# A change to a kernel

A Trainium2 kernel in raw Bass. Each change is traced through the code before it is run; then its result is given, and at the end why.

## The inputs

From the reference program:

~~~python
kernel_name = 'mk_adaln_d2_jaxref_r8_3ee3b4'
~~~

The reference program's inputs, by name, type and shape:

~~~text
L0_attn_x: float32 [1, 2048, 256]
L0_attn_Wq: float32 [256, 256]
L0_attn_bq: float32 [256]
L0_attn_Wk: float32 [256, 256]
L0_attn_bk: float32 [256]
L0_attn_Wv: float32 [256, 256]
L0_attn_bv: float32 [256]
L0_ffn_router_w: float32 [8, 256]
L0_ffn_gate_w: float32 [8, 256, 176]
L0_ffn_up_w: float32 [8, 256, 176]
L0_ffn_down_w: float32 [8, 176, 256]
L0_ffn_s_gate_w: float32 [256, 352]
L0_ffn_s_gate_b: float32 [352]
L0_ffn_s_up_w: float32 [256, 352]
L0_ffn_s_up_b: float32 [352]
L0_ffn_s_down_w: float32 [352, 256]
L0_ffn_s_down_b: float32 [256]
L0_c: float32 [1, 256]
L0_wmod: float32 [256, 1536]
L1_attn_A_l: float32 [32, 32]
L1_attn_r_l: float32 [1]
L1_attn_B_l: float32 [32, 32]
L1_attn_C_l: float32 [32, 32]
L1_ffn_weight: float32 [256, 256]
L1_ffn_bias: float32 [256]
L1_c: float32 [1, 256]
L1_wmod: float32 [256, 1536]
~~~

## The kernel

This version passes the check below. Parts that the changes do not touch are left out, as marked.

~~~python
from contextlib import ExitStack
import concourse.bass as bass
import numpy as np
from concourse import mybir
F32 = mybir.dt.float32
BF16 = mybir.dt.bfloat16
F32R = mybir.dt.float32r
I32, U32 = mybir.dt.int32, mybir.dt.uint32
ALU = mybir.AluOpType
ACT = mybir.ActivationFunctionType
AX = mybir.AxisListType
P = 128
T, D = 2048, 256
KT = D // P
NT = T // P
CH = 512
NC = T // CH
TPC = CH // P
H, DH = 16, 16
G = 4
NG = H // G
NU = NC * NG
MT = T // P
HALF = 64
BLK = 3
KR = BLK * DH
NM = 2
Q_PART = (0, 0, 1)
K_PART = (0, 1, 0)
# ... lines 30 to 36 stand in the diff
IH = I // 2
GW = KT * 2 * I
ST = -(-SI // P)
S_ROWS = [min(P, SI - P * s) for s in range(ST)]
DX = 32
PARTS = ((0, NT - TPC), (NT - TPC, TPC))
TILES = [2 * n + E - 1 for _, n in PARTS]
TS = sum(TILES)
XB = 4
YB = 3
ZERO_TILES = 4
ZERO_DMAS = -(-TS // ZERO_TILES) + (TILES[0] % ZERO_TILES > 0)
GU_PIECES = ((0, 2), (2, 4), (4, 6), (6, E))
EPS = 1e-5
LEAD = 5
PROJECTIONS = [("k", 0), ("k", 1), ("q", 0), ("k", 2), ("k", 3), ("q", 1), ("q", 2), ("q", 3)]
ITEMS = [(which, c, ft) for which, c in PROJECTIONS for ft in range(KT)]
EASY = 10
# ... lines 55 to 61 stand in the diff
    ctx = ExitStack()
    base = -(-nc.sbuf_base // 64) * 64
    top = [base]
    def region(nbytes):
        at = top[0]
        top[0] += -(-nbytes // 32) * 32
        assert top[0] <= nc.sbuf_usable_end, top[0]
        return at
    def at(name, shape, dt, offset):
        return nc.alloc_sbuf_tensor_at(name, shape, dt, offset=offset)
    def new(name, shape, dt=F32):
        n = int(np.prod(shape[1:])) * (2 if dt == BF16 else 4)
        return at(name, shape, dt, region(n))
    with ctx:
        x = new("x", [P, NT, D])
        early = region(E * GW * 4)
        hT_reg, wv_reg, wq_reg = early, early + KT * T * 4, early + KT * T * 4 + (KT + 1) * D * 4
        ident = new("ident", [P, P])
        wv_sb = at("wv_sb", [P, KT, D], F32, wv_reg)
        bv_row = at("bv_row", [P, D], F32, wv_reg + KT * D * 4)
        wq_sb = at("wq_sb", [P, KT, D], F32, wq_reg)
        rows0 = new("rows0", [P, 6, D])
        GCA, GSA, GA, GB, MCB, MSB = range(6)
        mcol = [new(f"mcol{n}", [P, 12]) for n in range(2)]
        mv0, rs0 = new("mv0", [P, NT, 2]), new("rs0", [P, NT])
        mv1, rs1 = new("mv1", [P, TPC, 2]), new("rs1", [P, TPC])
        bn_st = new("bn_st", [P, TPC, 6])
        veps = new("veps", [P, TPC])
        m05 = new("m05", [P, TPC])
        c_col = [new(f"c_col{n}", [P, KT]) for n in range(2)]
# ... lines 92 to 100 stand in the diff
        bg, bu = new("bg", [P, ST]), new("bu", [P, ST])
        AT_sb, BT_sb, CT_sb = new("AT_sb", [DX, DX]), new("BT_sb", [DX, DX]), new("CT_sb", [DX, DX])
        r_col = new("r_col", [P, 1])
        k_reg = region(H * T * 2)
        q_reg = region(4 * G * CH * 2)
        qp_reg = region(KT * 3 * T * 2)
        p_reg = region(2 * G * CH * 4)
        e_reg = region(8192)
        v_reg = region(MT * H * VW * 4)
        hT = at("hT", [P, KT, T], F32, hT_reg)
        kst = at("kst", [P, HP, T], F32R, k_reg)
        qst = at("qst", [P, 4, GP, CH], F32R, q_reg)
        xh = at("xh", [P, 2, TPC, D], F32, q_reg)
        q32 = at("q32", [P, 2, CH], F32, q_reg + 8192)
        parts = at("parts", [P, SLOTS, 2, CH], F32R, qp_reg)
        prob = at("prob", [P, 2, G, CH], F32, p_reg)
        o_sb = at("o_sb", [P, CH], F32, e_reg)
        o_tm = at("o_tm", [P, TPC, G, VW], F32, e_reg + 2048)
        att_u = at("att_u", [P, TPC, G, DH], F32, e_reg + 4096)
        xt = at("xt", [P, D], F32, e_reg + 5120)
        ones = at("ones", [P, P], F32, e_reg + 6144)
        vp = at("vp", [P, NG, MT, G, VW], F32, v_reg)
# ... lines 123 to 171 left out
        for n, (home, (_, tiles)) in enumerate(zip((v2, v3 + 6144), PARTS)):
            small = [home]
            sorts.append(dict(
# ... lines 175 to 177 left out
                slot=little(f"slot{n}", [P, tiles, 2]),
# ... lines 179 to 200 left out
        alpha = new("alpha", [P, KT])
# ... lines 202 to 211 left out
        ps = ctx.enter_context(nc.psum_tensor("ps", [P, 8, CH], F32))
        names = {}
        def sem(name):
            names[name] = ctx.enter_context(nc.semaphore(name))
            return names[name]
        x_in_s = [sem(f"x_loaded{c}") for c in range(NC)]
        c0_in, mod_a, mrow_read, ones_s = sem("c0_in"), sem("mod_a"), sem("mrow_read"), sem("ones_s")
        mod_in, wqk_in, wv_in, small_in = sem("mod_in"), sem("wqk_in"), sem("wv_in"), sem("small_in")
        consts, bias0 = sem("consts"), sem("bias0")
        c_ready, cb_ready, mcol_ps, mrow_ps = sem("c_ready"), sem("cb_ready"), sem("mcol_ps"), sem("mrow_ps")
        mcol_ready, mrow_ready, rows_step = sem("mcol_ready"), sem("mrow_ready"), sem("rows_step")
        var_s, rs_s, xh_s = sem("var_s"), sem("rs_s"), sem("xh_s")
        tr_ps, hT_s = sem("tr_ps"), sem("hT_s")
        proj_ps, hi_s, q32_s, lo_s, lo2_s = (sem("proj_ps"), sem("hi_s"), sem("q32_s"), sem("lo_s"), sem("lo2_s"))
        slot_out = [sem(f"slot_out{n}") for n in range(SLOTS)]
        v_ps, v_s, vb_s, vconst = sem("v_ps"), sem("v_s"), sem("vb_s"), sem("vconst")
# ... lines 228 to 234 stand in the diff
        ffw_in = [sem(f"ffw_in{n}") for n in range(3)]
        l1_in, mod1_in = sem("l1_in"), sem("mod1_in")
        shared_s, down_s, gu_hi_s, gu_lo_s = sem("shared_s"), sem("down_s"), sem("gu_hi_s"), sem("gu_lo_s")
        tables_s, zero_s, zero_in = sem("tables_s"), sem("zero_s"), sem("zero_in")
        h_full_s, h_lo_s, htm_s = sem("h_full_s"), sem("h_lo_s"), sem("htm_s")
        lg_ps, rt, lg_s, exp_s, chosen_s = sem("lg_ps"), sem("rt"), sem("lg_s"), sem("exp_s"), sem("chosen_s")
        sort_ps, slot_s, owner_s = sem("sort_ps"), sem("slot_s"), sem("owner_s")
        placed = [sem(f"placed{n}") for n in range(len(PARTS))]
        g_ps, u_ps, sig_s, t_s = sem("g_ps"), sem("u_ps"), sem("sig_s"), sem("t_s")
        hid_hi_s, hid_lo_s, hid_used, y_read = sem("hid_hi_s"), sem("hid_lo_s"), sem("hid_used"), sem("y_read")
        xg_in = [sem(f"xg_in{n}") for n in range(XB)]
        tin_ps, th_s, tl_s, gu_ps, sgt_s, hdt_s = (sem("tin_ps"), sem("th_s"), sem("tl_s"), sem("gu_ps"), sem("sgt_s"),
                                                   sem("hdt_s"))
        ht_ps, hh_s, hl_s, d_ps, yv_s = sem("ht_ps"), sem("hh_s"), sem("hl_s"), sem("d_ps"), sem("yv_s")
# ... lines 249 to 286 left out
        def _(sp):
# ... lines 288 to 294 left out
            for b in range(2):
                for m in range(NM):
                    row = HALF * b + KR + m
                    sp.dma_start(kst[row:row + 1].bitcast(F32).rearrange("p h t -> p (h t)").rearrange("p (a b) -> p a b", a=P),
                                 ones[:]).then_inc(kst_one, 16)
            def load_k(g, sem_):
                for b in range(2):
                    for r in range(BLK):
                        row = HALF * b + DH * r
                        sp.dma_start(kst[row:row + DH, GP * g:GP * (g + 1), :].bitcast(F32),
                                     kd[K_PART[r]].rearrange("(h b d) n -> b d h n", b=2, d=DH)[b][:, GP * g:GP * (g + 1), :]
                                     ).then_inc(sem_, 16)
            def load_q(g, c):
                for b in range(2):
                    for r in range(BLK):
                        row = HALF * b + DH * r
                        sp.dma_start(qst[row:row + DH, g, :, :].bitcast(F32),
                                     qd[Q_PART[r]].rearrange("(h b d) n -> b d h n", b=2, d=DH)[b][
                                         :, GP * g:GP * (g + 1), bass.ts(c, CH)]).then_inc(q_in, 16)
            def store_max(slot):
# ... lines 315 to 322 stand in the diff
                sp.dma_start(sd_raw[:, 0:ST - 1, :], sd_w[0:P * (ST - 1), :].rearrange("(t p) d -> p t d", p=P)).then_inc(sem_, 16)
                sp.dma_start(sd_raw[0:S_ROWS[-1], ST - 1, :], sd_w[P * (ST - 1):SI, :]).then_inc(sem_, 16)
            def load_gate_up(sem_):
                for k in range(KT):
                    for n, experts in enumerate((gate_w, up_w)):
                        sp.dma_start(gu_raw[:, :, k, n, :],
                                     experts.rearrange("e (k p) i -> k p e i", p=P)[k]).then_inc(sem_, 16)
            def load_down(sem_):
                for n in range(2):
                    sp.dma_start(d_raw[:, :, n, :], down_w.rearrange("e (n i) d -> n i e d", n=2)[n]).then_inc(sem_, 16)
            def zero_slots(lo, hi):
                for n in range(len(TILES)):
                    a, b = max(lo - TILES[0] * n, 0), min(hi - TILES[0] * n, TILES[n])
# ... lines 336 to 363 left out
            store_items(EASY, max(n for which, n in FILL[:BEFORE] if which == "i") + 1)
            sp.wait_ge(nm_s, 1)
            store_max(0)
            store_items(min(n for which, n in FILL[BEFORE:] if which == "i"), len(ITEMS))
            sp.wait_ge(nm_in, 16 * MAX_LOADS)
            for v in range(2, G):
                load_q(v, 0)
                sp.wait_ge(q_in, 16 * LOADS * (v + 1))
                sp.wait_ge(nm_s, v)
                store_max(v - 1)
                sp.wait_ge(nm_in, 16 * MAX_LOADS * v)
            for v in range(G, NU):
                c, g = v // NG, v % NG
                if v == G:
                    stored(sp, range(len(ITEMS) - SLOTS, len(ITEMS)))
                sp.wait_ge(sc_ps, G * MT * (v - NG + 1))
                load_q(g, c)
                sp.wait_ge(q_in, 16 * LOADS * (v + 1))
                sp.wait_ge(nm_s, v)
                store_max((v - 1) % NG)
                sp.wait_ge(nm_in, 16 * MAX_LOADS * v)
                if v == G:
                    load_shared(ffw_in[0])
                    sp.wait_ge(vb_s, MT // 2)
                    load_gate_up(ffw_in[1])
                    sp.wait_ge(zero_s, 1)
                zero_slots(ZERO_TILES * (v - G), min(ZERO_TILES * (v - G + 1), TS))
                if v == NU - 1:
                    sp.wait_ge(sc_ps, G * MT * (NU - NG + 1))
                    load_down(ffw_in[2])
            sp.wait_ge(nm_s, NU)
            store_max(NG - 1)
            def load_tile(i):
                n, rows = tile_rows(i)
# ... lines 398 to 402 left out
                sp.dma_start(xg[:, i % XB, :], x_slots[n][rows, :]).then_inc(xg_in[i % XB], 16)
            def store_tile(i):
                n, rows = tile_rows(i)
                sp.wait_ge(yv_s, i + 1)
                sp.dma_start(y_slots[n][rows, :], ysb[:, i % YB, :]).then_inc(y_out[i % YB], 16)
# ... lines 408 to 431 left out
        def _(pe):
            def mod_columns(n, wmod_n, bank, cols):
                for j in cols:
                    for k in range(KT):
                        last = nc.tensor.matmul(ps[:, bank, j:j + 1], wmod_n[:, k, P * j:P * (j + 1)],
                                                c_sil[n][:, k:k + 1], start=k == 0, stop=k == KT - 1)
                last.then_inc(mcol_ps, 1)
            def mod_row(wmod_n, cb_n, j, bank):
                for k in range(KT):
                    last = nc.tensor.matmul(ps[:, bank, :], cb_n[:, k, :], wmod_n[:, k, CH * j:CH * (j + 1)],
                                            start=k == 0, stop=k == KT - 1)
                return last
            def transposes(n, c):
# ... lines 445 to 447 left out
                for ft in range(KT):
                    for j in range(TPC):
                        last = nc.tensor.transpose(ps[:, ft, P * j:P * (j + 1)],
                                                   xh[:, q % 2, j, P * ft:P * (ft + 1)], ident[:])
# ... lines 452 to 501 left out
                last = mod_row(wmod_sb, cb, j, j)
            last.then_inc(mrow_ps, 1)
            pe.wait_ge(mcol_ready, 1)
            mod_columns(0, wmod_sb, 7, range(6, 10))
            pe.wait_ge(wv_in, 32)
            pe.wait_ge(mcol_ready, 2)
            for i in range(AHEAD):
                fill(i)
            def maxima(g, i, p, n):
                if not isinstance(n, int) or n >= 2:
                    pe.wait_ge(mx_read, n - 1)
                a, j, m = i // (2 * TPC), i // 2 % TPC, 2 * (i % 2) + p
                for b in range(2):
                    rows = slice(HALF * b, HALF * b + KR)
# ... lines 516 to 524 stand in the diff
                    run = (t + LEAD < MI and ahead >= 1) or (t + LEAD >= MI and ahead >= 2)
                    nxt = t + LEAD < MI
                    i = (t + LEAD) % MI
                    v, vg = (u + 1, (g + 1) % NG) if nxt else (u + 2, (g + 2) % NG)
                    if run and i == 0:
                        pe.wait_ge(q_in, (u + 3) * (16 * LOADS))
                    pairs = v * (2 * MI) + 2 * i
                    late = t == 4 and not first
# ... lines 533 to 546 stand in the diff
                    def next_maxima(p):
                        if run:
                            if late and p == 0:
                                pe.wait_ge(oT_s, u)
                            maxima(vg, i, p, pairs + p)
                    def weigh_before():
                        if t == 0 and not first:
                            weigh((g - 1) % NG, MT - 1)
                        if t >= 1:
                            pe.wait_ge(p_s, u * (G * MT) + G * t)
                            if t == 1 and not first:
                                pe.wait_ge(o_s, u)
                            weigh(g, t - 1)
                    score(0)
# ... lines 561 to 572 left out
                    if t == 3 and not first:
                        pe.wait_ge(o_s, u)
                        if ahead >= 1:
                            pe.wait_ge(mx_read, pairs + 1)
                        for j in range(TPC):
                            last = nc.tensor.transpose(ps[:, 0, P * j:P * (j + 1)], o_sb[:, P * j:P * (j + 1)], ident[:])
# ... lines 579 to 581 left out
            def weigh(g, t):
                for k in range(G):
                    last = nc.tensor.matmul(ps[VW * k:VW * (k + 1), 7, :], vp[:, g, t, k, :], prob[:, t % 2, k, :],
                                            start=t == 0, stop=t == MT - 1)
                last.then_inc(pv_s, 1)
            def fill_beside(i, p):
                f = AHEAD + i // 3 * 2 + i % 3
                if i % 3 < 2 and f < len(FILL):
                    fill(f, (p,))
            pe.wait_ge(kst_in[0], 16 * LOADS)
            pe.wait_ge(q_in, 16 * LOADS)
            pe.wait_ge(mrow_read, 1)
            for i in range(MI):
                for p in range(2):
# ... lines 596 to 613 stand in the diff
            with pe.Fori(0, NC - 1) as c:
                for g in range(1, NG + 1):
                    unit(c * NG + g, g % NG, 2)
            def turn(q, ft, bank, src):
                pe.wait_ge(xh_s, TPC * (q + 1))
                for j in range(TPC):
                    last = nc.tensor.transpose(ps[:, bank, P * j:P * (j + 1)], src[:, j, P * ft:P * (ft + 1)], ident[:])
                last.then_inc(tr_ps, 1)
            def turn1(c, ft):
                if c or ft:
                    pe.wait_ge(h_full_s, KT * c + ft)
                turn(ln(1, c), ft, 1, xh1)
            def hT_pair(part, k, c):
                return (hT_hi[:, c, k, :], hT_lo[:, (c * KT + k) * CH:(c * KT + k + 1) * CH])[part]
            def logits(c, bank, col):
# ... lines 629 to 632 left out
                for j in range(TPC):
                    n = 0
                    for k in range(KT):
                        tokens = slice(P * j, P * (j + 1))
                        for a, b in ((hT_pair(0, k, c), rw_hi), (hT_pair(0, k, c), rw_lo), (hT_pair(1, k, c), rw_hi)):
                            last = nc.tensor.matmul(ps[:, bank, col + E * j:col + E * (j + 1)], a[:, tokens], b[:, k, :],
# ... lines 639 to 657 left out
            unit(NU - 1, 3, 0, beside=beside_last, banks=(4, 5, 6, 3))
            PASSES = ((0, 0), (0, 1), (1, 0))
            def hidden(parts_, bank, n):
                c, s = divmod(n, ST)
                rows = S_ROWS[s]
                m = 0
                for k in range(KT):
                    for wp, hp in PASSES:
                        last = nc.tensor.matmul(ps[0:rows, bank + n % 2, :], parts_[wp][:, k, P * s:P * s + rows],
# ... lines 667 to 669 left out
            def down(n):
                c, s = divmod(n, ST)
                rows = S_ROWS[s]
                if s == 0 and c:
                    pe.wait_ge(y_read, c)
                for part, (a, b) in enumerate(((hid_hi, sd_hi), (hid_hi, sd_lo), (hid_lo, sd_hi))):
# ... lines 676 to 679 left out
                    for j in range(TPC):
                        last = nc.tensor.matmul(ps[:, 6 + j // 2, D * (j % 2):D * (j % 2 + 1)],
                                                a[0:rows, n % 2, P * j:P * (j + 1)], b[0:rows, s, :],
# ... lines 683 to 703 left out
            pe.wait_ge(p_s, NU * G * MT)
            weigh(NG - 1, MT - 1)
            hidden((sg_hi, sg_lo), 0, 1).then_inc(g_ps, 1)
            pe.wait_ge(o_s, NU)
            for j in range(TPC):
                last = nc.tensor.transpose(ps[:, 5, P * j:P * (j + 1)], o_sb[:, P * j:P * (j + 1)], ident[:])
# ... lines 710 to 725 left out
            def turn_in(i):
# ... lines 727 to 729 left out
                for ft in range(KT):
                    last = nc.tensor.transpose(ps[:, 0, P * ft:P * (ft + 1)], xg[:, i % XB, P * ft:P * (ft + 1)], ident[:])
# ... lines 732 to 759 left out
            def turn_hidden(i):
# ... lines 761 to 765 left out
                for n in range(2):
                    last = nc.tensor.transpose(ps[0:IH, 4, P * n:P * (n + 1)], hdt[:, i % 2, IH * n:IH * (n + 1)], ident[:])
# ... lines 768 to 789 left out
            def l1_weights():
                pe.wait_ge(bw_s, 1)
                pe.wait_ge(row_s, 2)
                for k in range(KT):
                    for o in range(KT):
                        last = nc.tensor.transpose(ps[:, 1, P * (KT * k + o):P * (KT * k + o + 1)],
                                                   bw[:, o, P * k:P * (k + 1)], ident[:])
                last.then_inc(bwT_ps, 1)
            def l1_turn(n, d):
                for ft, bank in enumerate((1, 5)):
                    turn(ln(n, d), ft, bank, xhs[d % 2])
# ... lines 801 to 819 left out
            def l1_product(d, right, done):
                for half, bank in enumerate((1, 5)):
                    for i in range(2):
                        j = 2 * half + i
                        for k in range(KT):
                            last = nc.tensor.matmul(ps[:, bank, D * i:D * (i + 1)], hTc[d % 2][:, k, P * j:P * (j + 1)],
# ... lines 826 to 876 left out
            def end_turn(m, h):
# ... lines 878 to 880 left out
                for ft in range(KT):
                    for j in range(2):
                        last = nc.tensor.transpose(ps[:, 4 * h, D * ft + P * j:D * ft + P * (j + 1)],
                                                   xhe[:, 2 * h + j, P * ft:P * (ft + 1)], ident[:])
# ... lines 885 to 919 left out
        def _(act):
# ... lines 921 to 933 left out
            act.wait_ge(bias0, 1)
            n_small = len(small)
            for b_sb, b in ((bg, sg_b), (bu, su_b)):
                act.dma_start(b_sb[:, 0:ST - 1], b[0:(ST - 1) * P].rearrange("(t p) -> p t", p=P),
                              allow_slow_non_contiguous=True).then_inc(small_in, 16)
                act.dma_start(b_sb[0:S_ROWS[-1], ST - 1:ST], b[(ST - 1) * P:SI].unsqueeze(1)).then_inc(small_in, 16)
            act.wait_ge(small_in, 16 * (n_small + 4))
            nc.scalar.activation(c_sil[1][:], c_col[1][:], ACT.Silu).then_inc(c_ready, 1)
            def item(n):
                which, c, ft = ITEMS[n]
                bias = (bk_col if which == "k" else bq_col)[:, ft:ft + 1]
                act.wait_ge(proj_ps, n + 1)
                if n >= SLOTS:
                    stored(act, (n - SLOTS,))
                nc.scalar.activation(halves_of(n)[:, 0], ps[:, 4 + n % 2, :], ACT.Identity, bias=bias).then_inc(hi_s, 1)
                if n >= EASY:
                    if n >= EASY + 2:
                        act.wait_ge(lo2_s, n - 2 - EASY + 1)
# ... lines 952 to 965 stand in the diff
                                         ps[:, 6 + n % 2, :].rearrange("p (j g k d) -> p g j k d", j=2, g=NG, k=G),
                                         ACT.Copy).then_inc(v_s, 1)
                else:
                    item(n)
            def leave_output(u):
                act.wait_ge(pv_s, (u + 1) * MT)
                nc.scalar.activation(o_sb[:], ps[:, 7, :], ACT.Copy).then_inc(o_s, 1)
            def leave_transposed(u, bank=0):
                act.wait_ge(oT_ps, u + 1)
                if isinstance(u, int) and u == NU - 1:
                    act.wait_ge(att_s, u)
                else:
                    act.wait_ge(nm_s, u + 2)
                nc.scalar.activation(o_tm[:].rearrange("p j k w -> p (j k w)"), ps[:, bank, :], ACT.Copy).then_inc(oT_s, 1)
            def router_exp(c):
                act.wait_ge(lg_s, c + 1)
                nc.scalar.activation(pr[:], lg[:], ACT.Exp).then_inc(exp_s, 1)
            def unit(u, first, ahead, exps={}, banks=(4, 5, 6)):
                for t in range(MT):
                    if t in exps:
                        router_exp(exps[t])
                    if t == 1 and not first:
                        leave_output(u - 1)
# ... lines 989 to 996 stand in the diff
                        nc.scalar.activation(prob[:, t % 2, k, :], ps[:, banks[(G * t + k) % len(banks)], :], ACT.Exp,
                                             scale=DH ** -0.5).then_inc(p_s, 1)
            unit(0, True, 2)
            with act.Fori(1, NU - 2) as u:
                unit(u, False, 2)
            unit(NU - 2, False, 1)
            unit(NU - 1, False, 0, exps={4: 0, 12: 1}, banks=(4, 5, 6, 3))
            leave_output(NU - 1)
            def gate_up_rounded(i):
                lo, hi = GU_PIECES[i]
                nc.scalar.activation(gu_hi[:, lo:hi].rearrange("p e k n i -> p (e k n i)"),
                                     gu_raw[:, lo:hi].rearrange("p e k n i -> p (e k n i)"), ACT.Copy).then_inc(gu_hi_s, 1)
            act.wait_ge(ffw_in[1], 16 * 2 * KT)
# ... lines 1010 to 1013 left out
            for n in range(ST * NC):
                c, s = divmod(n, ST)
                rows = S_ROWS[s]
# ... lines 1017 to 1019 left out
                nc.scalar.activation(sig[0:rows, n % 2, :], ps[0:rows, n % 2, :], ACT.Silu,
                                     bias=bg[0:rows, s:s + 1]).then_inc(sig_s, 1)
# ... lines 1022 to 1024 left out
                nc.scalar.activation(hid_hi[0:rows, n % 2, :], hid[0:rows, n % 2, :], ACT.Copy).then_inc(hid_hi_s, 1)
# ... lines 1026 to 1030 left out
            def input_rounded(i):
# ... lines 1032 to 1034 left out
                nc.scalar.activation(th[:, i % 2].rearrange("p k n -> p (k n)"), ps[:, 0, 0:D],
                                     ACT.Copy).then_inc(th_s, 1)
# ... lines 1037 to 1041 left out
            def hidden_rounded(i):
# ... lines 1043 to 1045 left out
                nc.scalar.activation(hh[:, i % 2].rearrange("p n t -> p (n t)"), ps[0:IH, 4, 0:2 * P],
                                     ACT.Copy).then_inc(hh_s, 1)
            def leave_tile(i):
# ... lines 1049 to 1051 left out
                nc.scalar.activation(ysb[:, i % YB, :], ps[:, 6, 0:D], ACT.Copy).then_inc(yv_s, 1)
            def l1_modulate(n, d):
                col = 0 if n == 2 else 6
                act.wait_ge(mcol_ready, 3)
                for ft, bank in enumerate((1, 5)):
                    act.wait_ge(tr_ps, KT * ln(n, d) + ft + 1)
                    nc.scalar.activation(hTc[d % 2][:, ft, :], ps[:, bank, :], ACT.Identity,
# ... lines 1059 to 1087 left out
                                         scale=mcol[1][:, col + 2 + ft:col + 3 + ft],
                                         bias=mcol[1][:, col + ft:col + 1 + ft]).then_inc(e_hc, 1)
            l1_modulate(3, 0)
            l1_modulate(2, 2)
            l1_modulate(3, 1)
            for h in range(2):
                end_modulate(0, h)
            l1_modulate(3, 2)
            for h in range(2):
                end_modulate(1, h)
        @block.vector
        def _(dve):
            steps = [0]
            def then(ins):
# ... lines 1102 to 1108 stand in the diff
                q = ln(n, c)
                mv = mv0[:, TPC * c:TPC * (c + 1), :] if n == 0 else mv1[:]
                if n or c:
                    dve.wait_ge(var_s, 2 * TPC * q)
                for j in range(TPC):
                    nc.vector.bn_stats(bn_st[:, j, :], x_cols(c * TPC + j)).then_inc(var_s, 1)
                dve.wait_ge(var_s, TPC * (2 * q + 1))
                if n:
                    dve.wait_ge(xh_s, TPC * q)
                for j in range(TPC):
                    nc.vector.bn_aggr(mv[:, j, :], bn_st[:, j, :]).then_inc(var_s, 1)
            def normalise(n, c):
                q = ln(n, c)
# ... lines 1122 to 1128 left out
                for j in range(TPC):
# ... lines 1130 to 1132 left out
                    nc.vector.tensor_scalar(dst, x_cols(t), mean, rs, ALU.subtract, ALU.mult).then_inc(xh_s, 1)
# ... lines 1134 to 1137 left out
            def columns(n, bank, lo, hi, ready):
                dve.wait_ge(mcol_ps, ready)
                then(nc.vector.tensor_copy(mcol[n][:, lo:hi], ps[:, bank, lo:hi]))
# ... lines 1141 to 1154 left out
            def shift_rows(mr, rows):
                then(nc.vector.scalar_tensor_tensor(rows[:, GCA, :], mr[:, 1, :], 1.0, rows[:, GA, :], ALU.add, ALU.mult))
                return nc.vector.tensor_tensor(rows[:, GSA, :], mr[:, 0, :], rows[:, GA, :], ALU.mult)
            def residue(n):
# ... lines 1159 to 1162 left out
                nc.vector.scalar_tensor_tensor(both[:, 1], ps[:, 4 + n % 2, :], bias, both[:, 0].bitcast(F32),
                                               ALU.add, ALU.subtract).then_inc(lo_s, 1)
# ... lines 1165 to 1189 left out
            for j in range(3):
                ins = nc.vector.tensor_copy(mrow[:, 2 * j:2 * j + 2, :].rearrange("p a d -> p (a d)"), ps[:, j, :])
            ins.then_inc(mrow_read, 1)
            dve.wait_ge(mrow_read, 1)
            columns(0, 7, 6, 10, 2)
            gate_row(rows0[:, GA, :], mrow[:, 2, :], rows0[:, GCA, :])
            gate_row(rows0[:, GB, :], mrow[:, 5, :], rows0[:, GCA, :])
            nc.vector.tensor_scalar(rows0[:, MCB, :], mrow[:, 4, :], 1.0, None, ALU.add)
            then(nc.vector.tensor_copy(rows0[:, MSB, :], mrow[:, 3, :]))
            shift_rows(mrow, rows0).then_inc(mrow_ready, 1)
            def reduce_pair(i, p, n):
                dve.wait_ge(mx_ps, n + 1)
                a, j, m = i // (2 * TPC), i // 2 % TPC, 2 * (i % 2) + p
                own = mxp[:].rearrange("p (b i) m -> p b i m", b=2)[:, :, TPC * a + j, m]
# ... lines 1204 to 1211 stand in the diff
            def unit(u, first, ahead, beside=None):
                for t in range(MT):
                    i = (t + LEAD) % MI
                    v = u + 1 if t + LEAD < MI else u + 2
# ... lines 1216 to 1226 stand in the diff
                        beside(t)
            for i in range(MI):
# ... lines 1229 to 1235 stand in the diff
            unit(0, True, 2)
            with dve.Fori(1, NU - 2) as u:
                unit(u, False, 2)
            def halves(c, ft, bank):
                i = KT * c + ft
                dve.wait_ge(tr_ps, KT * ln(1, c) + ft + 1)
                if i == 0:
                    dve.wait_ge(sc_ps, G * MT * (NU - 1))
                    dve.wait_ge(pv_s, MT * (NU - 2))
                if i >= 2:
                    dve.wait_ge(h_lo_s, i - 1)
                scale, shift = mcol[0][:, 8 + ft:9 + ft], mcol[0][:, 6 + ft:7 + ft]
                nc.vector.tensor_scalar(hT_hi[:, c, ft, :], ps[:, bank, :], scale, shift, ALU.mult, ALU.add)
                nc.vector.tensor_scalar(h32[ft][:], ps[:, bank, :], scale, shift, ALU.mult, ALU.add).then_inc(h_full_s, 1)
# ... lines 1250 to 1254 left out
            def router(c, bank, col):
# ... lines 1256 to 1258 left out
                logit = ps[:, bank, col:col + TPC * E].rearrange("p (t e) -> p t e", e=E)
                dve.wait_ge(lg_ps, c + 1)
                rt_then(nc.vector.tensor_reduce(r4[:], logit, AX.X, ALU.max))
                rt_then(nc.vector.tensor_copy(ce[:], logit))
                nc.vector.tensor_tensor(lg[:], ce[:], r4[:].unsqueeze(2).to_broadcast(all_e), ALU.subtract).then_inc(lg_s, 1)
                dve.wait_ge(exp_s, c + 1)
                rt_then(nc.vector.tensor_reduce(r4[:], pr[:], AX.X, ALU.add))
# ... lines 1266 to 1273 left out
                rt_then(nc.vector.tensor_reduce(own_rank, cmp_a[:], AX.X, ALU.add))
                nc.vector.tensor_scalar(chosen[:, TPC * c:TPC * (c + 1), :], own_rank, 2.0, None, ALU.is_lt).then_inc(chosen_s, 1)
            def shares(c):
                own_rank = rank[:, TPC * c:TPC * (c + 1), :]
                for k, top in enumerate((top0, top1)):
                    rt_then(nc.vector.scalar_tensor_tensor(ce[:], own_rank, float(k), pr[:], ALU.is_equal, ALU.mult))
                    rt_then(nc.vector.tensor_reduce(top[:], ce[:], AX.X, ALU.add))
# ... lines 1281 to 1284 left out
            def sort(part):
# ... lines 1286 to 1295 left out
                rt_then(nc.vector.tensor_reduce(s["tiles_of"][:], s["over"][:], AX.X, ALU.add))
                rt_then(nc.vector.tensor_tensor(s["earlier"][:], s["tiles_of"][:].unsqueeze(1).to_broadcast([P, E, E]), tri[:],
                                                ALU.mult))
                rt_then(nc.vector.tensor_reduce(first[:], s["earlier"][:], AX.X, ALU.add))
                rt_then(nc.vector.scalar_tensor_tensor(s["place"][:], first[:].unsqueeze(1).to_broadcast([P, tiles, E]), float(P),
                                                       earlier_tokens, ALU.mult, ALU.add))
                for k in range(2):
                    rt_then(nc.vector.scalar_tensor_tensor(s["own"][:], own_rank, float(k), s["place"][:], ALU.is_equal, ALU.mult))
                    rt_then(nc.vector.tensor_reduce(s["slot"][:, :, k], s["own"][:], AX.X, ALU.add))
                nc.vector.tensor_copy(slots[:, t0:t0 + tiles, :], s["slot"][:]).then_inc(slot_s, 1)
# ... lines 1306 to 1308 left out
                rt_then(nc.vector.tensor_reduce(s["ends"][:], s["begun"][:], AX.X, ALU.add))
# ... lines 1310 to 1340 left out
            def gate_up_rest(i):
# ... lines 1342 to 1344 left out
                nc.vector.tensor_tensor(gu_lo[:, lo:hi].rearrange(flat), gu_raw[:, lo:hi].rearrange(flat),
                                        gu_hi[:, lo:hi].bitcast(F32).rearrange(flat), ALU.subtract).then_inc(gu_lo_s, 1)
# ... lines 1347 to 1350 left out
            def beside_shared(n):
                if n == 0:
                    dve.wait_ge(pv_s, MT * (NU - 1))
# ... lines 1354 to 1367 left out
                if n == 7:
                    dve.wait_ge(pv_s, MT * NU)
# ... lines 1370 to 1373 left out
            for n in range(ST * NC):
                s = n % ST
                rows = S_ROWS[s]
# ... lines 1377 to 1380 left out
                full = hid[0:rows, n % 2, :]
                nc.vector.scalar_tensor_tensor(full, ps[0:rows, 2 + n % 2, :], bu[0:rows, s:s + 1], sig[0:rows, n % 2, :],
                                               ALU.add, ALU.mult).then_inc(t_s, 1)
                dve.wait_ge(hid_hi_s, n + 1)
                nc.vector.tensor_tensor(hid_lo[0:rows, n % 2, :], full, hid_hi[0:rows, n % 2, :].bitcast(F32),
                                        ALU.subtract).then_inc(hid_lo_s, 1)
                beside_shared(n)
            add_shared(NC - 1)
            def input_rest(i):
                dve.wait_ge(th_s, i + 1)
                nc.vector.tensor_tensor(tl[:, i % 2].rearrange("p k n -> p (k n)"), ps[:, 0, 0:D],
                                        th[:, i % 2].rearrange("p k n -> p (k n)").bitcast(F32), ALU.subtract).then_inc(tl_s, 1)
# ... lines 1393 to 1397 left out
            def hidden_rest(i):
                dve.wait_ge(hh_s, i + 1)
                nc.vector.tensor_tensor(hl[:, i % 2].rearrange("p n t -> p (n t)"), ps[0:IH, 4, 0:2 * P],
                                        hh[:, i % 2].rearrange("p n t -> p (n t)").bitcast(F32), ALU.subtract).then_inc(hl_s, 1)
# ... lines 1402 to 1405 left out
            def columns_of_l1():
                dve.wait_ge(row_s, 3)
                for n in range(2):
                    piece = mrow1[:, 3 * n:3 * n + 2, :].rearrange("p a (k n) -> p (a k) n", k=KT)
                    then(nc.vector.tensor_tensor(diag[:, 4 * n:4 * n + 4, :], piece,
                                                 ident[:].unsqueeze(1).to_broadcast([P, 4, P]), ALU.mult))
                    then(nc.vector.tensor_reduce(mcol[1][:, 6 * n:6 * n + 4], diag[:, 4 * n:4 * n + 4, :], AX.X, ALU.add))
# ... lines 1413 to 1419 left out
            def binarise():
                then(nc.vector.tensor_reduce(alpha[:], w1_sb[:], AX.X, ALU.add, apply_absolute_value=True))
# ... lines 1422 to 1426 left out
            def binarise_end():
                then(nc.vector.tensor_tensor(bw[:], bw[:], w1_sb[:], ALU.subtract))
# ... lines 1429 to 1454 left out
            def gated_identity():
                ga = rows1[:, GA1, :].rearrange("p (k n) -> p k n", k=KT)
                then(nc.vector.tensor_tensor(gated_id[:], ga, ident[:].unsqueeze(1).to_broadcast([P, KT, P]), ALU.mult))
# ... lines 1458 to 1472 left out
            def attend(d):
                if d == 0:
                    dve.wait_ge(za_ps, 1)
                    for rows in (slice(DX, 2 * DX), slice(2 * DX, P)):
                        nc.vector.tensor_tensor(x[rows, 0, :], x[rows, 0, :], ps[rows, 1, 0:D], ALU.add)
# ... lines 1478 to 1561 left out
            def end_normalise(m, h):
# ... lines 1563 to 1566 left out
                for j in (2 * h, 2 * h + 1):
                    nc.vector.tensor_scalar(xhe[:, j, :], x[:, END + j, :], mve[:, j, 0:1], rse[:, j:j + 1],
                                            ALU.subtract, ALU.mult).then_inc(e_xh, 1)
# ... lines 1570 to 1598 left out
        def _(pool):
# ... lines 1600 to 1605 left out
            then(nc.gpsimd.memset(ident[:], 0.0))
            nc.gpsimd.affine_select(ident[:], ident[:], [[-1, P]], ALU.not_equal, 1.0, base=0,
# ... lines 1608 to 1618 left out
                pool.wait_ge(rs_s, 2 * (q + 1))
            for c in range(NC):
                deviation(0, c)
            def residue(n):
                pool.wait_ge(q32_s, n - EASY + 1)
                both = halves_of(n)
                nc.gpsimd.tensor_tensor(both[:, 1], q32[:, n % 2, :], both[:, 0].bitcast(F32), ALU.subtract).then_inc(lo2_s, 1)
            pool.wait_ge(proj_ps, EASY)
            pool.wait_ge(mrow_ready, 1)
            v_flat = vp[:].rearrange("p g t k w -> p (g t k) w")
            nc.gpsimd.memset(v_flat[:, :, DH + 1:VW], 0.0)
            nc.gpsimd.memset(v_flat[:, :, DH], 1.0).then_inc(vconst, 1)
            pool.wait_ge(vconst, 1)
            pool.wait_ge(wv_in, 32)
# ... lines 1633 to 1641 stand in the diff
                if which == "v":
                    pool.wait_ge(v_s, n + 1)
                    for j in range(2):
                        v_n = vp[:, :, 2 * n + j, :, 0:DH]
                        last = nc.gpsimd.tensor_tensor(v_n, v_n, bv_row[:].rearrange("p (g k d) -> p g k d", g=NG, k=G), ALU.add)
                    last.then_inc(vb_s, 1)
                else:
                    residue(n)
            def residual(lo, hi):
                for t in range(lo, hi):
                    then(nc.gpsimd.tensor_scalar(xt[:], x[:, t, :], mv0[:, t, 0:1], rs0[:, t:t + 1],
                                                 ALU.subtract, ALU.mult))
                    then(nc.gpsimd.tensor_tensor(xt[:], xt[:], rows0[:, GCA, :], ALU.mult))
                    then(nc.gpsimd.tensor_tensor(xt[:], xt[:], rows0[:, GSA, :], ALU.add))
                    then(nc.gpsimd.tensor_tensor(x[:, t, :], x[:, t, :], xt[:], ALU.add))
            def add_attention(u, c, g):
                pool.wait_ge(rec_s, u + 1)
                nc.gpsimd.tensor_tensor(att_u[:], o_tm[:, :, :, 0:DH], rec[:].unsqueeze(3).to_broadcast([P, TPC, G, DH]),
                                        ALU.mult).then_inc(att_step, 1)
                pool.wait_ge(att_step, u * 2 + 1)
                w = G * DH
# ... lines 1663 to 1668 left out
            pool.wait_ge(nm_s, 1)
            residual(0, NT // 2)
            split_max(1)
            pool.wait_ge(nm_s, 2)
# ... lines 1673 to 1676 left out
            def router_constants():
                nc.gpsimd.tensor_copy(rw_hi[:], rw[:]).then_inc(tables_s, 1)
                pool.wait_ge(tables_s, 1)
                nc.gpsimd.tensor_tensor(rw_lo[:], rw[:], rw_hi[:].bitcast(F32), ALU.subtract).then_inc(tables_s, 1)
# ... lines 1681 to 1688 left out
            def gated(raw, rows):
                return nc.gpsimd.tensor_tensor(raw, raw, rows0[0:rows, GB, :].unsqueeze(1).to_broadcast([rows, raw.shape[1], D]), ALU.mult)
            def shared_rounded():
# ... lines 1692 to 1699 left out
                nc.gpsimd.tensor_tensor(sg_lo[:], sg_raw[:], sg_hi[:].bitcast(F32), ALU.subtract).then_inc(shared_s, 1)
                nc.gpsimd.tensor_tensor(su_lo[:], su_raw[:], su_hi[:].bitcast(F32), ALU.subtract).then_inc(shared_s, 1)
                nc.gpsimd.tensor_tensor(sd_lo[0:last_rows, ST - 1, :], sd_raw[0:last_rows, ST - 1, :],
                                        sd_hi[0:last_rows, ST - 1, :].bitcast(F32), ALU.subtract)
                nc.gpsimd.tensor_tensor(sd_lo[:, 0:ST - 1, :], sd_raw[:, 0:ST - 1, :], sd_hi[:, 0:ST - 1, :].bitcast(F32),
                                        ALU.subtract).then_inc(shared_s, 1)
# ... lines 1706 to 1710 left out
            def down_rounded():
                pool.wait_ge(sc_ps, G * MT * (NU - NG + 2))
                nc.gpsimd.tensor_copy(d_hi[:], d_raw[:]).then_inc(down_s, 1)
                pool.wait_ge(down_s, 2)
                nc.gpsimd.tensor_tensor(d_lo[:], d_raw[:], d_hi[:].bitcast(F32), ALU.subtract).then_inc(down_s, 1)
            def tokens_by_row(c):
                dst = h_tm[c == NC - 1][:, TPC * c if c < NC - 1 else 0:TPC * (c + 1) if c < NC - 1 else TPC, :]
                pool.wait_ge(xh_s, TPC * (ln(1, c) + 1))
                if c == 0:
                    pool.wait_ge(pv_s, MT * (NU - 2))
# ... lines 1721 to 1723 left out
            def input_rest(c):
                for ft in range(KT):
                    i = KT * c + ft
                    pool.wait_ge(h_full_s, i + 1)
                    nc.gpsimd.tensor_tensor(hT_lo[:, CH * i:CH * (i + 1)], h32[ft][:],
                                            hT_hi[:, c, ft, :].bitcast(F32), ALU.subtract).then_inc(h_lo_s, 1)
            for u in range(NU - 1):
# ... lines 1731 to 1746 left out
                if u + 2 < NU:
                    split_max(u + 2)
                    pool.wait_ge(nm_s, u + 3)
# ... lines 1750 to 1758 left out
            def gate_up_rest(i):
# ... lines 1760 to 1762 left out
                nc.gpsimd.tensor_tensor(gu_lo[:, lo:hi].rearrange(flat), gu_raw[:, lo:hi].rearrange(flat),
                                        gu_hi[:, lo:hi].bitcast(F32).rearrange(flat), ALU.subtract).then_inc(gu_lo_s, 1)
# ... lines 1765 to 1778 left out
            pool.wait_ge(sc_ps, G * MT * NU)
            input_rest(NC - 1)
            place(0, range(7, PARTS[0][1]))
            pool.wait_ge(pv_s, MT * NU)
# ... lines 1783 to 1863 left out
~~~

## The check

Each version is built for the chip and then run in the instruction-level simulator with its race detector on. The run must end, and the outputs must be finite and agree with the reference within bounds. A version can fail by a data race, a semaphore race, a deadlock, NaN or inf, wrong values, a read of memory that it has not written, or a refusal by the build. The simulator fills memory that was never written with NaN and refuses most reads of bytes that still belong to an earlier tile. The race detector takes semaphore waits and drains, with what follows from them, as order. Queue order serves between TensorE's matmuls and transposes, except in the row-tile case below; on another engine it does not order a compute instruction's write after an earlier compute instruction's read, whatever the distance. It also counts as data races, when nothing orders them, two engines on one PSUM bank and 32-partition quadrant, reads included; two matmuls from different row tiles of one tiling mode into one bank and quadrant; and two Pool instructions in which different Q7 cores both read or both write the same 16 partitions, the cores being counted from each operand's start partition. A wait on an engine's compute instruction covers its earlier compute instructions. Most reads of SBUF or PSUM bytes last written under another tensor's name are refused, padding included.

## Change 1, to the kernel above

~~~diff
--- before.py
+++ after.py
@@ -30,7 +30,9 @@
 HP = H // 2
 GP = G // 2
 LOADS = 2 * BLK
-MAX_LOADS = 2 * NM
+QD = 32
+NQ = P // QD
+MAX_LOADS = 2 * NM * NQ
 SLOTS = 6
 VW = 32
 E, I, SI = 8, 176, 352
@@ -55,7 +57,6 @@
 FILL = [("v", 0), ("v", 1), ("i", 10), ("i", 11)] + [("v", i) for i in range(2, 8)] + [("i", n) for n in range(12, 16)]
 AHEAD = 2
 BEFORE = 13
-TURN_MAX = MT + 1 - LEAD
 MI = G * TPC
 def build(nc, x_in, wq, bq, wk, bk, wv, bv, routerT, gate_w, up_w, down_w, sg_w, sg_b, su_w, su_b,
           sd_w, sd_b, c0, wmod0, AT, r_l, BT, CT, w1, b1, c1, wmod1, out):
@@ -92,9 +93,8 @@
         c_sil = [new(f"c_sil{n}", [P, KT]) for n in range(2)]
         bq_col, bk_col = new("bq_col", [P, KT]), new("bk_col", [P, KT])
         mxp = new("mxp", [P, MI, NC])
-        nmx = new("nmx", [P, MI])
-        nm32 = new("nm32", [MI, P])
-        nmp = new("nmp", [MI, NM, P], F32R)
+        nmx, nmT = new("nmx", [P, QD]), new("nmT", [P, QD])
+        nmp = new("nmp", [P, NM, QD], F32R)
         rec = new("rec", [P, TPC, G])
         rw = new("rw", [P, KT, E])
         rw_hi, rw_lo = new("rw_hi", [P, KT, E], F32R), new("rw_lo", [P, KT, E], F32R)
@@ -228,7 +228,7 @@
         kst_in = [sem(f"kst_in{g}") for g in range(3)]
         kst_one, q_in, nm_in = sem("kst_one"), sem("q_in"), sem("nm_in")
         mx_ps, mx_read, nmx_s = sem("mx_ps"), sem("mx_read"), sem("nmx_s")
-        nmT_ps, nmT_s, nm_step, nm_s = sem("nmT_ps"), sem("nmT_s"), sem("nm_step"), sem("nm_s")
+        nmT_s, nm_step, nm_s = sem("nmT_s"), sem("nm_step"), sem("nm_s")
         sc_ps, p_s, pv_s, o_s, oT_ps, oT_s = sem("sc_ps"), sem("p_s"), sem("pv_s"), sem("o_s"), sem("oT_ps"), sem("oT_s")
         rec_s, att_step, att_s = sem("rec_s"), sem("att_step"), sem("att_s")
         res_step = sem("res_step")
@@ -315,8 +315,11 @@
                 for b in range(2):
                     for m in range(NM):
                         row = HALF * b + KR + m
-                        sp.dma_start(qst[row:row + 1, slot, :, :].bitcast(F32).rearrange("p k (j n) -> p (k j) n", j=TPC),
-                                     nmp[MI // 2 * b:MI // 2 * (b + 1), m, :].bitcast(F32)).then_inc(nm_in, 16)
+                        rows = qst[row:row + 1, slot, :, :].bitcast(F32).rearrange("p k (j n) -> p (k j) n", j=TPC)
+                        for q in range(NQ):
+                            at_ = QD * q + MI // 2 * b
+                            sp.dma_start(rows[:, :, QD * q:QD * (q + 1)],
+                                         nmp[at_:at_ + MI // 2, m, :].bitcast(F32)).then_inc(nm_in, 16)
             def load_shared(sem_):
                 sp.dma_start(sg_raw[:], sg_w.rearrange("(k p) i -> p k i", p=P)).then_inc(sem_, 16)
                 sp.dma_start(su_raw[:], su_w.rearrange("(k p) i -> p k i", p=P)).then_inc(sem_, 16)
@@ -516,9 +519,6 @@
                     last = nc.tensor.matmul(ps[:, 2 * p + b, :], qst[rows, g, a, P * j:P * (j + 1)],
                                             kst[rows, GP * g + a, CH * m:CH * (m + 1)], start=True, stop=True)
                 last.then_inc(mx_ps, 1)
-            def max_row(v, bank):
-                pe.wait_ge(nmx_s, v + 1)
-                nc.tensor.transpose(ps[0:MI, bank, 0:P], nmx[:], ident[:]).then_inc(nmT_ps, 1)
             def unit(u, g, ahead, first=False, beside=None, banks=(4, 5, 6)):
                 pe.wait_ge(nm_in, (u + 1) * (16 * MAX_LOADS))
                 for t in range(MT):
@@ -533,14 +533,10 @@
                     def score(k):
                         n = G * t + k
                         bank = banks[n % len(banks)]
-                        turn_max = k == 2 and t == TURN_MAX and ahead >= 1
                         if n >= len(banks):
                             pe.wait_ge(p_s, u * (G * MT) + n - len(banks) + 1)
                         elif n == 0 and not first:
                             pe.wait_ge(p_s, u * (G * MT))
-                        if turn_max:
-                            max_row(u + 1, bank)
-                            pe.wait_ge(nmT_s, u + 2)
                         rows = slice(HALF * (k % 2), HALF * (k % 2) + KR + NM)
                         nc.tensor.matmul(ps[:, bank, :], kst[rows, GP * g + k // 2, P * t:P * (t + 1)],
                                          qst[rows, g, k // 2, :], start=True, stop=True).then_inc(sc_ps, 1)
@@ -596,18 +592,15 @@
                     maxima(0, i, p, 2 * i + p)
                     fill_beside(i, p)
             pe.wait_ge(mx_read, 2 * MI)
-            max_row(0, 2)
             pe.wait_ge(kst_in[1], 16 * LOADS)
             pe.wait_ge(q_in, 16 * LOADS * 2)
             for i in range(LEAD):
                 for p in range(2):
-                    if i == 0 and p == 1:
-                        pe.wait_ge(nmT_s, 1)
                     maxima(1, i, p, 2 * MI + 2 * i + p)
                     fill_beside(MI + i, p)
             pe.wait_ge(vb_s, MT // 2)
             pe.wait_ge(vconst, 1)
-            pe.wait_ge(kst_one, 16 * MAX_LOADS)
+            pe.wait_ge(kst_one, 16 * 2 * NM)
             pe.wait_ge(q32_s, len(ITEMS) - EASY)
             pe.wait_ge(kst_in[2], 32 * LOADS)
             unit(0, 0, 2, first=True)
@@ -952,14 +945,8 @@
                     nc.scalar.activation(q32[:, n % 2, :], ps[:, 4 + n % 2, :], ACT.Identity, bias=bias).then_inc(q32_s, 1)
             for n in range(EASY):
                 item(n)
-            def max_rows(v, bank):
-                act.wait_ge(nmT_ps, v + 1)
-                act.wait_ge(nm_s, v)
-                nc.scalar.activation(nm32[:], ps[0:MI, bank, 0:P], ACT.Copy).then_inc(nmT_s, 1)
             act.wait_ge(mrow_ready, 1)
             for f, (which, n) in enumerate(FILL):
-                if f == BEFORE:
-                    max_rows(0, 2)
                 if which == "v":
                     act.wait_ge(v_ps, n + 1)
                     nc.scalar.activation(vp[:, :, 2 * n:2 * n + 2, :, 0:DH],
@@ -989,8 +976,6 @@
                     if t == 4 and not first:
                         leave_transposed(u - 1)
                     for k in range(G):
-                        if k == 2 and t == TURN_MAX and ahead >= 1:
-                            max_rows(u + 1, banks[(G * t + k) % len(banks)])
                         act.wait_ge(sc_ps, u * (G * MT) + G * t + k + 1)
                         if k == 0 and not (first and t < 2):
                             act.wait_ge(pv_s, u * MT + t - 1)
@@ -1102,7 +1087,7 @@
                 steps[0] += 1
                 ins.then_inc(rows_step, 1)
                 dve.wait_ge(rows_step, steps[0])
-            for b_sb in (bg, bu):
+            for b_sb in (bg, bu, nmx):
                 last = nc.vector.memset(b_sb[:], 0.0)
             last.then_inc(bias0, 1)
             def statistics(n, c):
@@ -1204,8 +1189,12 @@
                 nc.vector.tensor_reduce(own, ps[:, 2 * p:2 * p + 2, :], AX.X, ALU.max).then_inc(mx_read, 1)
             def negative_max(v):
                 dve.wait_ge(mx_read, (v + 1) * (2 * MI))
-                dve.wait_ge(nmT_ps, v)
-                nc.vector.tensor_reduce(nmx[:], mxp[:], AX.X, ALU.max, negate=True).then_inc(nmx_s, 1)
+                nc.vector.tensor_reduce(nmx[:, 0:MI], mxp[:], AX.X, ALU.max, negate=True).then_inc(nmx_s, 1)
+            def turn_max(v):
+                dve.wait_ge(nmx_s, v + 1)
+                if not isinstance(v, int) or v:
+                    dve.wait_ge(nm_s, v)
+                nc.vector.transpose(nmT[:], nmx[:]).then_inc(nmT_s, 1)
             def invert_sums(u):
                 dve.wait_ge(oT_s, u + 1)
                 nc.vector.reciprocal(rec[:], o_tm[:, :, :, DH]).then_inc(rec_s, 1)
@@ -1216,11 +1205,10 @@
                     run = (t + LEAD < MI and ahead >= 1) or (t + LEAD >= MI and ahead >= 2)
                     if run:
                         for p in range(2):
-                            if i == 0 and p == 0:
-                                dve.wait_ge(nmx_s, v)
                             reduce_pair(i, p, v * (2 * MI) + 2 * i + p)
                     if t + LEAD == MI - 1 and ahead >= 1:
                         negative_max(u + 1)
+                        turn_max(u + 1)
                     if t == 5 and not first:
                         invert_sums(u - 1)
                     if beside:
@@ -1229,7 +1217,8 @@
                 for p in range(2):
                     reduce_pair(i, p, 2 * i + p)
             negative_max(0)
-            dve.wait_ge(nmx_s, 1)
+            dve.wait_ge(bias0, 1)
+            turn_max(0)
             for i in range(LEAD):
                 for p in range(2):
                     reduce_pair(i, p, 2 * MI + 2 * i + p)
@@ -1633,9 +1622,9 @@
             def split_max(v):
                 pool.wait_ge(nmT_s, v + 1)
                 pool.wait_ge(nm_in, v * (16 * MAX_LOADS))
-                nc.gpsimd.tensor_copy(nmp[:, 0, :], nm32[:]).then_inc(nm_step, 1)
+                nc.gpsimd.tensor_copy(nmp[:, 0, :], nmT[:]).then_inc(nm_step, 1)
                 pool.wait_ge(nm_step, v + 1)
-                nc.gpsimd.tensor_tensor(nmp[:, 1, :], nm32[:], nmp[:, 0, :].bitcast(F32), ALU.subtract).then_inc(nm_s, 1)
+                nc.gpsimd.tensor_tensor(nmp[:, 1, :], nmT[:], nmp[:, 0, :].bitcast(F32), ALU.subtract).then_inc(nm_s, 1)
             for f, (which, n) in enumerate(FILL):
                 if f == BEFORE:
                     split_max(0)
~~~

### Trace

1. The diff, in order.
- Constants: QD=32, NQ=4, and MAX_LOADS goes from 4 to 16. TURN_MAX goes.
- Buffers: nmx [128,16] becomes [128,32], nm32 becomes nmT [128,32], and nmp becomes [128,2,32].
- Semaphore nmT_ps goes.
- store_max: four DMAs per (b,m), one per q.
- PE: max_row, its calls and the nmT_s waits go. The kst_one target becomes 16*2*NM.
- ACT: max_rows and its calls go.
- DVE: a memset of nmx joins bias0. negative_max writes 16 columns and loses its nmT_ps wait. turn_max is new. reduce_pair's caller loses the nmx_s wait, and a bias0 wait precedes turn_max(0).
- Pool: split_max reads nmT.

2. Layout. MI=16, and column index is 8*b + 4*a + j. The Trainium skill's VectorE page says its transpose works in independent 32×32 blocks. For [128,32] these are four blocks, one per quadrant: nmT[32q+i, r] = nmx[32q+r, i]. Token 32q+r of column i is therefore in partition 32q+i.

3. DMA indices. For b=0,q=0 the source is partitions 0:8, landing in tokens 0:32 of each of the 8 (k j) blocks. For b=1,q=1 it is 40:48, landing in 32:64. For b=1,q=3 it is 104:112, landing in 96:128. Each source is [8,32] against [1,8,32]: 256 elements on both sides. Block row i=8b+4a+j meets (k j)=4a+j of half b, which is the old mapping. The destination is one partition and its last dimension is contiguous, so no later dimension steps partitions.

4. Are columns 16:32 of nmx defined? `for b_sb in (bg, bu, nmx)` zeroes all 32, and the bias0 increment rides on the nmx memset, the last of the three. `dve.wait_ge(bias0, 1)` stands before turn_max(0). ACT's wait on bias0 still covers the bg and bu memsets, because a wait covers earlier instructions of that engine. negative_max(0) overwrites columns 0:16 before that wait, but it has waited mx_read >= 32, incremented by later DVE instructions, so the memset is covered. Nothing undefined reaches nmp.

5. Can negative_max(v) overwrite nmx while transpose v-1 reads it, now that the nmT_ps wait is gone? Queue order would not serve. For v=1 it waits mx_read >= 64. Transpose 0 was issued after reduce 31 and before reduce 32, so reaching 64 covers it. For v=2, transpose 1 is issued in unit 0 at t=10. Ten reductions follow at t=11..15 and 22 more in unit 1 at t=0..10, and the wait is 96. The last, v=15, waits 512 in unit 14 in the same way. Ordered.

6. mxp: the removed nmx_s wait kept the next reduce_pair from overwriting it during negative_max. turn_max(v) waits `nmx_s, v + 1` directly after negative_max(v), before any later reduce_pair. That wait also orders the transpose's read of nmx.

7. nmT: turn_max(v) waits nm_s >= v, with v=0 exempt. nm_s rides on Pool's second read of nmT and also covers the copy. split_max(v) waits nmT_s >= v+1. Its write of nmp waits nm_in >= 256*v, which is all 16 DMAs of every earlier unit. The second Pool operation waits nm_step.

8. Could the DVE wait deadlock? In unit u at t=10 it needs nm_s >= u+1. The maxima it has just reduced came from PE inside unit u, and PE entered unit u only after nm_in >= 256*(u+1), after store_max(u), which followed nm_s >= u+1. The condition is already met. For v=0 no such wait is made. At startup, Pool's split_max(0) needs only transpose 0, which needs the 32 initial maxima and no later FILL entry.

9. Counts. One store_max gives 2*2*4=16 DMAs, or 256. SP waits 16*MAX_LOADS*v with 16*MAX_LOADS now 256, and PE waits (u+1)*256. The ones loads still make four DMAs, and the kst_one wait is 64. SP drains nm_in before the next store, so no partial count is shared between units.

10. PSUM after the removals. The PE nmx_s wait used to cover all reductions before later bank use. maxima(v,...) waits only n-1, so after n=511 the reads 510 (banks 0,1) and 511 (banks 2,3) are not covered by mx_read on PE. Unit 15 uses banks (4,5,6,3), and its score n=3 writes bank 3. Is that a race? At unit 15's start PE waits nm_in >= 4096. That needs store_max of unit 15, then nm_s 16, then nmT_s 16, then the transpose, which follows nmx_s 16 and mx_read 512. The chain closes it. In unit 14, t=11..15 issue no maxima, and the bank 0 transpose at t=3 keeps its mx_read wait.

11. In the startup code PE keeps `mx_read, 2 * MI` before maxima(1,...), so banks 0 to 3 are free. The removed nmT_s wait guarded only the old transpose in bank 2. The nmT_s wait in score guarded only the borrowed score bank, and the p_s wait for that bank stays above it.

12. ACT's lost waits: max_rows(0) had nm_s >= 0, which is empty. The later ones guarded nm32. leave_transposed keeps `nm_s, u + 2`, which orders o_tm after Pool's earlier add_attention only through left-out Pool lines that the diff does not touch.

13. Overwriting xh bytes with store_max(0): nm_s 1 now follows DVE's mx_ps waits, which cover PE's maxima and the earlier PE transposes of xh. Maxima read only KR=48 rows of each half, so the DMA rows 48, 49, 112 and 113 are not touched by them.

14. Legality. The transpose is fp32, SBUF to SBUF, both dimensions multiples of 32, on VectorE. Pool operands all start at partition 0, so each Q7 core keeps its own 16 partitions. Space shrinks: nmx +64 bytes, nm32 to nmT −384, nmp −768. The Trainium skill does not say how large a semaphore value may be; nm_in ends at 4096.

15. Weighing. No fault was met. The riskiest new access is nmx's rewrite after the DVE transpose, closed by the mx_read wait in negative_max; next is bank 3 in the last unit, closed through nm_in. The remaining doubt is how the builder treats the transpose and the 4096 count. The forecast is that the version passes.

Verdict before the run: it passes the check (chance of passing: 86 in 100).

### Result

The version passed the check. It also gave the right result on a Trainium2 chip.

## Why change 1 passed

A near version deadlocked:

~~~text
DeadlockException: Deadlock detected!
simulate(): machine quiescent with 25 timeline(s) still parked — deadlock:
  core 0 I-11486: parked on SemWait { wait: SyncWait { sync_type: semaphore, id: 150, ant_name: Some("nmT_s"), wait_mode: sem_ge_imm, wait_value: Some(2), wait_reg: None }, receive_overhead_ns: 8 }
  core 0 I-1285: parked on SemWait { wait: SyncWait { sync_type: semaphore, id: 144, ant_name: Some("kst_one"), wait_mode: sem_ge_imm, wait_value: Some(256), wait_reg: None }, receive_overhead_ns: 12 }
[cut]
~~~

From that version to this one:

~~~diff
--- before.py
+++ after.py
@@ -31,5 +31,7 @@
 GP = G // 2
 LOADS = 2 * BLK
-MAX_LOADS = 2 * NM * (P // 32)
+QD = 32
+NQ = P // QD
+MAX_LOADS = 2 * NM * NQ
 SLOTS = 6
 VW = 32
@@ -57,6 +59,4 @@
 BEFORE = 13
 MI = G * TPC
-QD = 32
-NQ = P // QD
 def build(nc, x_in, wq, bq, wk, bk, wv, bv, routerT, gate_w, up_w, down_w, sg_w, sg_b, su_w, su_b,
           sd_w, sd_b, c0, wmod0, AT, r_l, BT, CT, w1, b1, c1, wmod1, out):
@@ -601,5 +601,5 @@
             pe.wait_ge(vb_s, MT // 2)
             pe.wait_ge(vconst, 1)
-            pe.wait_ge(kst_one, 16 * MAX_LOADS)
+            pe.wait_ge(kst_one, 16 * 2 * NM)
             pe.wait_ge(q32_s, len(ITEMS) - EASY)
             pe.wait_ge(kst_in[2], 32 * LOADS)
~~~

The easiest place to break was a constant with two meanings. `MAX_LOADS` counted both the DMAs of one `store_max` and the four loads of `ones` into `kst`. The change splits each store by `q`, so `MAX_LOADS = 2 * NM * NQ` becomes 16. The ones loop still runs 2 × NM = 4 DMAs of 16, so `kst_one` ends at 64. PE's wait was rewritten as `pe.wait_ge(kst_one, 16 * 2 * NM)`, which is 64. The `nm_in` waits rightly keep 16 × 16 = 256 per unit.

The near version left `pe.wait_ge(kst_one, 16 * MAX_LOADS)`. Its message shows that wait parked at 256, a value four DMAs cannot reach. PE therefore never enters `unit(0, 0, 2, first=True)`, the rest of unit 1's maxima are never issued, and DVE never reaches `turn_max(1)`. The parked `nmT_s` wait for 2 fits `split_max(1)`, which waits `v + 1`. The other edits between the two versions only move definitions.

The rule comes from the code and the message: a wait must not ask for more than the increments issued.

Removing the `nmT_ps` wait is also safe. `negative_max(v)` waits `mx_read` for 32(v+1), a count that needs reductions issued after transpose v-1.

The trace in hindsight. Step 9 decided it: four ones DMAs, a target of 64, and 256 per unit on `nm_in`. That is exactly the place where the near version stopped. Steps 5, 6 and 10 close the other real risks: the rewrite of `nmx`, the reuse of `mxp`, and bank 3 in the last unit, where the chain from `nm_in` 4096 back to `mx_read` 512 recounts correctly.

Step 12 rests partly on left-out Pool lines, as it says itself. The pass settles the doubts left in step 15: the build accepted the transpose, and the `nm_in` count of 4096 worked in the simulator and on the chip.

To carry over. When a change splits one group of DMAs and raises a shared count constant, list every wait that uses the constant and recount the increments behind each, since another semaphore's DMAs may not have been split.
